# Graph attention layer followed by a top-2 mixture-of-experts feed-forward layer

A Trainium2 kernel in raw Bass, and a series of changes to it. Each change is traced through the code, then its result is given.

The first part walks 32 graphs of 256 nodes as a software pipeline: each engine runs the same sequence of ticks, and a call such as `edge_scores(k.back(2))` handles the graph that entered two ticks ago. Per graph the kernel normalises the rows, forms masked attention scores and a softmax, adds the residual, normalises again and computes gate logits; every four graphs `choose`, `count` and `place` select two experts per row and give each row a place in a DRAM table, to which gpsimd scatters it. The second part runs the expert feed-forward over tiles of 256 rows and adds the results into the output. Small rings of SBUF buffers and shared PSUM banks carry the data, and counting semaphores with thresholds computed from the graph index order all engines and DMAs.

## The inputs

The reference program's inputs, by name, type and shape:

~~~text
x: float32 [32, 256, 256]
adj: int32 [32, 256, 256]
L0_gnn_attn_w_src: float32 [256]
L0_gnn_attn_w_dst: float32 [256]
L0_gnn_attn_b: float32 [1]
L0_ffn_Wg: float32 [256, 8]
L0_ffn_bg: float32 [8]
L0_ffn_W1: float32 [8, 256, 1024]
L0_ffn_b1: float32 [8, 1024]
L0_ffn_W2: float32 [8, 1024, 256]
L0_ffn_b2: float32 [8, 256]
~~~

## The kernel

This version passes the check below. Parts that the changes do not touch are left out, as marked.

~~~python
from contextlib import ExitStack
import concourse.bass as bass
from concourse import mybir
F32 = mybir.dt.float32
F16 = mybir.dt.float16
BF16 = mybir.dt.bfloat16
I32 = mybir.dt.int32
ALU = mybir.AluOpType
ACT = mybir.ActivationFunctionType
AX = mybir.AxisListType
P = 128
GRAPHS = 32
N = 256
H = 256
E = 8
FF = 1024
RB = N // P
KT = H // P
FT = FF // P
TOKENS = GRAPHS * N
TRASH = P
TILE = 256
SUB = TILE // P
TILES = (2 * TOKENS) // TILE + E - 1
REGION = TOKENS + TILE
NULL_BASE = E * REGION
WORDS = H + 4
EPS = 1e-5
SLOPE = 0.2
BIG = 1e30
WSCALE = 256.0
U = 8
BATCH = 4
COLS = BATCH * RB
HALF = KT * FF
STAGES = 45
class At:
    def __init__(self, unit, m, o):
        self.unit, self.m, self.o = unit, m, o
        self.i = unit * m + o
    def back(self, n):
        return At(self.unit, self.m, self.o - n)
    def slot(self, n):
        return self.o % n
    def turn(self, n):
        return (self.unit // n) * self.m + self.o // n
    def within(self, n):
        return not isinstance(self.i, int) or 0 <= self.i < n
    def past(self, n):
        return not isinstance(self.i, int) or self.i >= n
def capped(value, n):
    return min(value, n) if isinstance(value, int) else value
def build_gat_moe(nc, x, adj, w_src, w_dst, attn_b, w_gate, b_gate, w1, b1, w2, b2, out):
    rows = nc.dram_tensor("expert_rows", [NULL_BASE + TILE, WORDS], F32, kind="Internal").ap()
# ... lines 55 to 60 left out
    with ctx:
        def sb(name, shape, dt):
            return ctx.enter_context(nc.sbuf_tensor(name, shape, dt))[tuple(slice(0, n) for n in shape)]
        def sem(name):
            return ctx.enter_context(nc.semaphore(name))
        ctx.enter_context(nc.allow_non_contiguous_dma(reason="a few small vectors"))
        ctx.enter_context(nc.allow_low_precision(reason="places are whole numbers below 2^24"))
        W = sb("W", [P, E * 4 * HALF], F16)
        arena_at = [4 * 4 * HALF]
        def arena(words, dt=F32):
            a = arena_at[0]
            arena_at[0] += 2 * words
            assert arena_at[0] <= E * 4 * HALF
            v = W[:, a:a + 2 * words]
            return v if dt == F16 else v.bitcast(dt)
        xb = [arena(RB * H).rearrange("p (r h) -> p r h", r=RB) for _ in range(8)]
        adjb = [arena(RB * N, I32).rearrange("p (r n) -> p r n", r=RB) for _ in range(4)]
# ... lines 78 to 168 left out
        bank = [ctx.enter_context(nc.psum_tensor(f"bank{i}", [P, 512], F32)) for i in range(4)]
        o_ps = ctx.enter_context(nc.psum_tensor("o_ps", [P, RB, 512], F32))
        bank += [None, None] + [ctx.enter_context(nc.psum_tensor(f"bank{i}", [P, 512], F32)) for i in (6, 7)]
# ... lines 172 to 204 left out
        ad_ready = sem("ad_ready")
        ad_copied = sem("ad_copied")
        diag_ready = sem("diag_ready")
        mask_ready = sem("mask_ready")
# ... lines 209 to 219 left out
        logits_ready = sem("logits_ready")
        logits_copied = sem("logits_copied")
        choose_steps = sem("choose_steps")
        prefix_ready = sem("prefix_ready")
# ... lines 224 to 245 left out
        def settle(eng, who):
            eng.sem_inc(passed[who], 1)
        CONSTS = 23
        CHOOSE = 13
        PLACE = 12
        PLAN = 18
        def ticks(eng, tick):
            for k in range(2 * U):
                tick(At(U, k // U, k % U))
            with eng.Fori(2, GRAPHS // U) as m:
                for k in range(U):
                    tick(At(U, m, k))
            for k in range(GRAPHS, STAGES):
                tick(At(U, k // U, k % U))
        SPLIT_STEPS = 2 * ((E - 2 + 1) // 2) + 1
        TURNS = (TILES - SPLIT_STEPS) // 2 - 1
# ... lines 262 to 270 left out
        def w_at(e, part):
            return (e * 4 + part) * HALF
        block = ctx.enter_context(nc.Block())
        @block.sync
        def _(sp):
            def load_x(g):
                if g.within(GRAPHS):
                    if g.past(8):
                        sp.wait_ge(x2_steps, 3 * (g.i - 7))
                    settle(sp, "sp")
                    sp.dma_start(xb[g.slot(8)], x_rows[bass.ds(g.i, 1)].rearrange("g p r h -> (g p) r h"))\
                        .then_inc(x_in[g.slot(8)], 16)
            def load_adj(g):
                if g.within(GRAPHS):
                    if g.past(4):
                        sp.wait_ge(mask_ready, g.i - 3)
                    settle(sp, "sp")
                    sp.dma_start(adjb[g.slot(4)], adj_rows[bass.ds(g.i, 1)].rearrange("g p r n -> (g p) r n"))\
                        .then_inc(adj_in[g.slot(4)], 16)
            def store_x2(g):
                if g.within(GRAPHS):
                    sp.wait_ge(x2_steps, 3 * (g.i + 1))
                    settle(sp, "sp")
                    sp.dma_start(out_rows[bass.ds(g.i, 1)].rearrange("g p r h -> (g p) r h"), x2[g.slot(4)])\
                        .then_inc(x2_stored[g.slot(4)], 16)
            def load_w(q):
                if q >= 2:
                    sp.wait_ge(w_lo, q - 1)
                src = w1_rows if q % 2 == 0 else w2_rows
                sp.dma_start(stage[q % 2][:, :].rearrange("p (k f) -> p k f", k=KT if q % 2 == 0 else FT),
                             src[q // 2]).then_inc(w_in[q % 2], 16)
            load_x(At(U, 0, 0))
# ... lines 303 to 314 left out
            def tick(k):
                store_x2(k.back(9))
                if not (isinstance(k.i, int) and k.i == 1):
                    load_adj(k.back(1))
                if not (isinstance(k.i, int) and k.i == 0):
                    load_x(k)
                if isinstance(k.i, int) and k.i == U - 1:
                    load_w(0)
                    load_w(1)
                    sp.wait_ge(vconst_done, 1)
                    sp.dma_start(out[TOKENS:TOKENS + TRASH, :], template[:, 0, 0:H]).then_inc(trash_zeroed, 16)
                if isinstance(k.i, int) and k.i == GRAPHS + 2:
                    sp.wait_ge(const_steps, CONSTS)
                    sp.dma_start(rows[NULL_BASE:NULL_BASE + TILE, :].rearrange("(s p) w -> p s w", p=P),
                                 template[:, :, :]).then_inc(padded, 16)
# ... lines 330 to 340 left out
            def step(t):
                if t.within(TILES):
# ... lines 343 to 350 left out
                    sp.dma_start(xr[t.slot(2)][:, :, :],
                                 rows[bass.ds(base, TILE), :].rearrange("(s p) w -> p s w", p=P))\
                        .then_inc(xr_in[t.slot(2)], 16)
                if isinstance(t.i, int) and t.i < E - 2:
                    load_w(2 * (t.i + 2))
                    load_w(2 * (t.i + 2) + 1)
            steps(sp, step)
        @block.gpsimd
        def _(pool):
            done = [0]
            def const(ins):
                done[0] += 1
                ins.then_inc(const_steps, 1)
                pool.wait_ge(const_steps, done[0])
# ... lines 365 to 391 left out
            const(nc.gpsimd.iota(rowbuf[:, :, H:H + 1].bitcast(I32), pattern=[[P, 2 * COLS], [0, 1]],
                                 base=-2 * BATCH * N, channel_multiplier=1))
            pool.wait_ge(vconst_done, 1)
            const(nc.gpsimd.iota(template[:, 0, H:H + 1].bitcast(I32), pattern=[[0, 1]], base=TOKENS,
# ... lines 396 to 399 left out
            def root1(g):
                if g.within(GRAPHS):
                    pool.wait_ge(stats1_steps, 4 * (g.i + 1))
                    if g.past(1):
                        pool.wait_ge(root1_steps, 2 * g.i)
                    settle(pool, "pool")
                    nc.gpsimd.tensor_tensor(var1[:, :], mv1[g.slot(2)][:, :, 1], eps[:, :], ALU.add)\
                        .then_inc(root1_steps, 1)
                    pool.wait_ge(root1_steps, 2 * g.i + 1)
                    if g.past(2):
                        pool.wait_ge(nf_ready, 2 * (g.i - 1))
                    settle(pool, "pool")
                    nc.gpsimd.tensor_tensor(rstd1[g.slot(2)][:, :], var1[:, :], minus_half[:, :], ALU.pow)\
                        .then_inc(root1_steps, 1)
            def root2(g):
                if g.within(GRAPHS):
                    pool.wait_ge(stats2_steps, 4 * (g.i + 1))
                    if g.past(1):
                        pool.wait_ge(root2_steps, 2 * g.i)
                    settle(pool, "pool")
                    nc.gpsimd.tensor_tensor(var2[:, :], mv2[g.slot(2)][:, :, 1], eps[:, :], ALU.add)\
                        .then_inc(root2_steps, 1)
                    pool.wait_ge(root2_steps, 2 * g.i + 1)
                    if g.past(2):
                        pool.wait_ge(xn_ready, 2 * (g.i - 1))
                    settle(pool, "pool")
                    nc.gpsimd.tensor_tensor(rstd2[g.slot(2)][:, :], var2[:, :], minus_half[:, :], ALU.pow)\
                        .then_inc(root2_steps, 1)
            def scatter(g):
                if g.within(GRAPHS):
                    pool.wait_ge(xn_ready, 2 * (g.i + 1))
                    pool.wait_ge(place_steps, PLACE * (g.turn(BATCH) + 1))
                    settle(pool, "pool")
                    for r in range(RB):
                        c = RB * g.slot(8) + r
                        for places in (slot_1, slot_2):
                            nc.gpsimd.indirect_dma_start(rows, bass.IndirectOffsetOnAxis(ap=places[:, c:c + 1], axis=0),
                                                         rowbuf[:, c, :], None).then_inc(scatter_done[g.slot(8)], 16)
            def free(g):
                if g.within(GRAPHS - 8):
                    pool.wait_ge(scatter_done[g.slot(8)], 64 * (g.turn(8) + 1))
                    pool.sem_inc(rows_free, 1)
            def tick(k):
                free(k.back(14))
                scatter(k.back(13))
                root1(k)
                root2(k.back(5))
            pool.sem_inc(rows_free, 8)
            ticks(pool, tick)
            for i, s in enumerate(x2_stored):
                pool.wait_ge(s, 16 * GRAPHS // 4)
            pool.wait_ge(trash_zeroed, 16)
            def step(t):
                v = t.back(2)
                if v.within(TILES):
                    pool.wait_ge(yout_ready, 2 * (v.i + 1))
                    pool.wait_ge(tok_copied, v.i + 1)
                    settle(pool, "pool")
                    for s in range(SUB):
                        nc.gpsimd.indirect_dma_start(
                            out, bass.IndirectOffsetOnAxis(ap=place_tok[v.slot(2)][:, s:s + 1], axis=0),
                            yout[v.slot(2)][:, s, :], None, compute_op=ALU.add).then_inc(added, 16)
                        pool.wait_ge(added, 16 * (SUB * v.i + s + 1))
                        settle(pool, "pool")
                if t.within(TILES):
                    pool.wait_ge(xr_in[t.slot(2)], 16 * (t.turn(2) + 1))
                    settle(pool, "pool")
                    nc.gpsimd.tensor_copy(place_tok[t.slot(2)][:, :], xr[t.slot(2)][:, :, H].bitcast(I32))\
# ... lines 468 to 470 left out
        def _(sc):
            nc_act = nc.scalar.activation
            def exps(g):
                if g.within(GRAPHS):
                    sc.wait_ge(rowmax_steps, 5 * (g.i + 1))
                    if g.past(2):
                        sc.wait_ge(probs_turned, g.i - 1)
                    for r in range(RB):
                        nc_act(e1[g.slot(2)][:, r, :], s_ps[:, r, :], ACT.Exp,
                               bias=ebias[g.slot(2)][:, 0, r:r + 1]).then_inc(exp_ready, 1)
                        nc_act(e2[g.slot(2)][:, r, :], s_ps[:, r, :], ACT.Exp,
                               bias=ebias[g.slot(2)][:, 1, r:r + 1], scale=SLOPE).then_inc(exp_ready, 1)
            def normalise(g):
                if g.within(GRAPHS):
                    sc.wait_ge(shift1_ready, g.i + 1)
                    if g.past(4):
                        sc.wait_ge(attn_ready, g.i - 3)
                    p = g.slot(2)
                    for r in range(RB):
                        nc_act(nf[g.slot(4)][:, r, 0:H], xb[g.slot(8)][:, r, :], ACT.Identity,
                               bias=shift1[p][:, r:r + 1], scale=rstd1[p][:, r:r + 1]).then_inc(nf_ready, 1)
            def copy_nfT(g):
                if g.within(GRAPHS):
                    sc.wait_ge(nfT_ready, g.i + 1)
                    if g.past(2):
                        sc.wait_ge(ad_ready, g.i - 1)
                    nc_act(nfT[g.slot(2)], nfT_ps, ACT.Copy).then_inc(nfT_copied, 1)
            def copy_probsT(g):
                if g.within(GRAPHS):
                    sc.wait_ge(probs_turned, g.i + 1)
                    if g.past(2):
                        sc.wait_ge(attn_ready, g.i - 1)
                    nc_act(probsT[g.slot(2)], probsT_ps, ACT.Copy).then_inc(probsT_ready, 1)
            def normalise2(g):
                if g.within(GRAPHS):
                    sc.wait_ge(shift2_ready, g.i + 1)
                    sc.wait_ge(rows_free, g.i + 1)
                    p = g.slot(2)
                    for r in range(RB):
                        nc_act(rowbuf[:, RB * g.slot(8) + r, 0:H], x2[g.slot(4)][:, r, :], ACT.Identity,
                               bias=shift2[p][:, r:r + 1], scale=rstd2[p][:, r:r + 1]).then_inc(xn_ready, 1)
            def copy_xnT(g):
                if g.within(GRAPHS):
                    sc.wait_ge(xnT_ready, g.i + 1)
                    if g.past(2):
                        sc.wait_ge(logits_ready, g.i - 1)
                    nc_act(xnT[g.slot(2)], xnT_ps, ACT.Copy).then_inc(xnT_copied, 1)
            def gate(b):
                sc.wait_ge(choose_steps, CHOOSE * (b + 1))
                nc_act(gate_e[:, :], gate_e[:, :], ACT.Exp).then_inc(gate_exp, 1)
            def split_hi(q):
                sc.wait_ge(w_in[q % 2], 16 * (q // 2 + 1))
                if q // 2 >= 4:
                    sc.wait_ge(plan_steps, PLAN)
                    for s in x2_stored:
                        sc.wait_ge(s, 16 * GRAPHS // 4)
                a = w_at(q // 2, 2 * (q % 2))
                nc_act(W[:, a:a + HALF], stage[q % 2][:, :], ACT.Copy, scale=WSCALE).then_inc(w_hi, 1)
            def tick(k):
                exps(k.back(3))
                normalise2(k.back(6))
                normalise(k.back(1))
                b = k.back(12)
                if k.o % BATCH == 0 and b.within(GRAPHS):
                    gate(b.turn(BATCH))
                copy_probsT(k.back(4))
                copy_nfT(k.back(1))
                copy_xnT(k.back(6))
            sc.wait_ge(const_steps, 3)
            nc_act(gate_e[:, 0:1], ones[:, 0:1], ACT.Exp).then_inc(passed["act"], 1)
            sc.wait_ge(passed["act"], 1)
            ticks(sc, tick)
            for q in range(4):
                split_hi(q)
            def x_hi(t):
                if t.within(TILES):
                    sc.wait_ge(xT_ready, t.i + 1)
                    if t.past(2):
                        sc.wait_ge(hidden_ready, 4 * (t.i - 1))
                    nc_act(xTh[t.slot(2)][:, :, :], xT_ps, ACT.Copy).then_inc(xT_hi, 1)
            def silu(t):
                if t.within(TILES):
                    e = sc.value_load(tile_expert[0:1, bass.ds(t.i, 1)], min_val=0, max_val=E - 1)
                    for j in range(4):
                        sc.wait_ge(hidden_ready, 4 * t.i + j + 1)
                        if j > 1 or t.past(1):
# ... lines 557 to 575 left out
            def step(t):
                weigh(t.back(2))
                silu(t)
                x_hi(t.back(-1))
                if isinstance(t.i, int) and t.i < E - 2:
                    split_hi(2 * (t.i + 2))
                    split_hi(2 * (t.i + 2) + 1)
            steps(sc, step)
        @block.vector
        def _(dve):
# ... lines 586 to 595 left out
            def stats1(g):
                if g.within(GRAPHS):
                    dve.wait_ge(x_in[g.slot(8)], 16 * (g.turn(8) + 1))
                    if g.past(1):
                        dve.wait_ge(stats1_steps, 4 * g.i)
                    for r in range(RB):
                        v.bn_stats(stat1[:, r, :], xb[g.slot(8)][:, r, :]).then_inc(stats1_steps, 1)
                    yield
                    dve.wait_ge(stats1_steps, 4 * g.i + 2)
                    if g.past(2):
                        dve.wait_ge(shift1_ready, g.i - 1)
                    settle(dve, "dve")
                    for r in range(RB):
                        v.bn_aggr(mv1[g.slot(2)][:, r, :], stat1[:, r, :]).then_inc(stats1_steps, 1)
            def stats2(g):
                if g.within(GRAPHS):
                    dve.wait_ge(x2_steps, 3 * (g.i + 1))
                    if g.past(1):
                        dve.wait_ge(stats2_steps, 4 * g.i)
                    for r in range(RB):
                        v.bn_stats(stat2[:, r, :], x2[g.slot(4)][:, r, :]).then_inc(stats2_steps, 1)
                    yield
                    dve.wait_ge(stats2_steps, 4 * g.i + 2)
                    if g.past(2):
                        dve.wait_ge(shift2_ready, g.i - 1)
                    settle(dve, "dve")
                    for r in range(RB):
                        v.bn_aggr(mv2[g.slot(2)][:, r, :], stat2[:, r, :]).then_inc(stats2_steps, 1)
            def shifts1(g):
                if g.within(GRAPHS):
                    dve.wait_ge(root1_steps, 2 * (g.i + 1))
                    if g.past(2):
                        dve.wait_ge(nf_ready, 2 * (g.i - 1))
                    p = g.slot(2)
                    v.scalar_tensor_tensor(out=shift1[p][:, :], in0=mv1[p][:, :, 0], scalar=-1.0, in1=rstd1[p][:, :],
                                           op0=ALU.mult, op1=ALU.mult).then_inc(shift1_ready, 1)
            def shifts2(g):
                if g.within(GRAPHS):
                    dve.wait_ge(root2_steps, 2 * (g.i + 1))
                    if g.past(2):
                        dve.wait_ge(xn_ready, 2 * (g.i - 1))
                    p = g.slot(2)
                    v.scalar_tensor_tensor(out=shift2[p][:, :], in0=mv2[p][:, :, 0], scalar=-1.0, in1=rstd2[p][:, :],
                                           op0=ALU.mult, op1=ALU.mult).then_inc(shift2_ready, 1)
            def mask(g):
                if g.within(GRAPHS):
                    dve.wait_ge(adj_in[g.slot(4)], 16 * (g.turn(4) + 1))
                    if g.past(2):
                        dve.wait_ge(scores_ready, g.i - 1)
                    v.tensor_tensor(noedge[g.slot(2)], adjb[g.slot(4)], minus_eye[:, :, :], ALU.is_equal)\
                        .then_inc(mask_ready, 1)
            def copy_ad(g):
                if g.within(GRAPHS):
                    dve.wait_ge(ad_ready, g.i + 1)
                    v.tensor_tensor(ad[g.slot(2)][:, :, :], ad_ps, ad_bias[:, :, :], ALU.add).then_inc(ad_copied, 1)
            def spread(g):
                if g.within(GRAPHS):
                    dve.wait_ge(ad_copied, g.i + 1)
                    if g.past(2):
                        dve.wait_ge(scores_ready, g.i - 1)
                    v.tensor_tensor(diag[g.slot(2)], ident[:, :].unsqueeze(1).to_broadcast((P, RB, P)),
                                    ad[g.slot(2)][:, :, 1:2].to_broadcast((P, RB, P)), ALU.mult)\
                        .then_inc(diag_ready, 1)
            def row_max(g):
                if g.within(GRAPHS):
                    a = ad[g.slot(2)][:, :, 0]
                    done = 5 * g.i
                    dve.wait_ge(ad_copied, g.i + 1)
                    dve.wait_ge(scores_ready, g.i + 1)
                    v.tensor_reduce(rmax[:, :], s_ps, AX.X, ALU.max).then_inc(rowmax_steps, 1)
                    yield
                    dve.wait_ge(rowmax_steps, done + 1)
                    v.tensor_tensor(rz[:, :], rmax[:, :], a, ALU.add).then_inc(rowmax_steps, 1)
                    yield
                    dve.wait_ge(rowmax_steps, done + 2)
                    v.scalar_tensor_tensor(out=rm[:, :], in0=rz[:, :], scalar=SLOPE, in1=rz[:, :],
                                           op0=ALU.mult, op1=ALU.max).then_inc(rowmax_steps, 1)
                    yield
                    dve.wait_ge(rowmax_steps, done + 3)
                    if g.past(2):
                        dve.wait_ge(exp_ready, 4 * (g.i - 1))
                    v.tensor_tensor(ebias[g.slot(2)][:, 0, :], a, rm[:, :], ALU.subtract)\
                        .then_inc(rowmax_steps, 1)
                    v.scalar_tensor_tensor(out=ebias[g.slot(2)][:, 1, :], in0=a, scalar=SLOPE, in1=rm[:, :],
                                           op0=ALU.mult, op1=ALU.subtract).then_inc(rowmax_steps, 1)
            def join(g):
                if g.within(GRAPHS):
                    dve.wait_ge(exp_ready, 4 * (g.i + 1))
                    p = g.slot(2)
                    v.tensor_tensor(e1[p], e1[p], e2[p], ALU.max).then_inc(probs_ready, 1)
            def residual(g):
                if g.within(GRAPHS):
                    dve.wait_ge(attn_ready, g.i + 1)
                    if g.past(1):
                        dve.wait_ge(x2_steps, 3 * g.i)
                    v.reciprocal(rinv[:, :], o_ps[:, :, H]).then_inc(x2_steps, 1)
                    yield
                    dve.wait_ge(x2_steps, 3 * g.i + 1)
                    if g.past(4):
                        dve.wait_ge(x2_stored[g.slot(4)], 16 * g.turn(4))
                        dve.wait_ge(xn_ready, 2 * (g.i - 3))
                    for r in range(RB):
                        v.scalar_tensor_tensor(out=x2[g.slot(4)][:, r, :], in0=o_ps[:, r, 0:H], scalar=rinv[:, r:r + 1],
                                               in1=xb[g.slot(8)][:, r, :], op0=ALU.mult, op1=ALU.add)\
                            .then_inc(x2_steps, 1)
            def copy_logits(g):
                if g.within(GRAPHS):
                    dve.wait_ge(logits_ready, g.i + 1)
                    c = RB * g.slot(BATCH)
                    v.tensor_tensor(lg[:, c:c + RB, :], lg_ps, bg_sb[:, :, :], ALU.add).then_inc(logits_copied, 1)
            def over_experts(a):
                return a.unsqueeze(2).to_broadcast((P, COLS, E))
            def choose(b):
                flat = lambda t: t[:, :, :].rearrange("p c e -> p (c e)")
                done = CHOOSE * b
                dve.wait_ge(logits_copied, BATCH * (b + 1))
                v.tensor_reduce(top1[:, :], lg[:, :, :], AX.X, ALU.max).then_inc(choose_steps, 1)
                yield
                dve.wait_ge(choose_steps, done + 1)
                v.tensor_tensor(hit[:, :, :], lg[:, :, :], over_experts(top1[:, :]), ALU.is_equal)\
                    .then_inc(choose_steps, 1)
                yield
                dve.wait_ge(choose_steps, done + 2)
                v.tensor_tensor(hit[:, :, :], hit[:, :, :], rank[:, :, :], ALU.mult).then_inc(choose_steps, 1)
                yield
                dve.wait_ge(choose_steps, done + 3)
                v.tensor_reduce(rank1[:, :], hit[:, :, :], AX.X, ALU.max).then_inc(choose_steps, 1)
                yield
                dve.wait_ge(choose_steps, done + 4)
                v.tensor_tensor(first[:, :, :], rank[:, :, :], over_experts(rank1[:, :]), ALU.is_equal)\
                    .then_inc(choose_steps, 1)
                yield
                dve.wait_ge(choose_steps, done + 5)
                v.scalar_tensor_tensor(out=flat(lg2), in0=flat(first), scalar=-BIG, in1=flat(lg),
                                       op0=ALU.mult, op1=ALU.add).then_inc(choose_steps, 1)
                yield
                dve.wait_ge(choose_steps, done + 6)
                v.tensor_reduce(top2[:, :], lg2[:, :, :], AX.X, ALU.max).then_inc(choose_steps, 1)
                yield
                dve.wait_ge(choose_steps, done + 7)
                v.tensor_tensor(hit[:, :, :], lg2[:, :, :], over_experts(top2[:, :]), ALU.is_equal)\
                    .then_inc(choose_steps, 1)
                yield
                dve.wait_ge(choose_steps, done + 8)
                v.tensor_tensor(hit[:, :, :], hit[:, :, :], rank[:, :, :], ALU.mult).then_inc(choose_steps, 1)
                yield
                dve.wait_ge(choose_steps, done + 9)
                v.tensor_reduce(rank2[:, :], hit[:, :, :], AX.X, ALU.max).then_inc(choose_steps, 1)
                yield
                dve.wait_ge(choose_steps, done + 10)
                v.tensor_tensor(second[:, :, :], rank[:, :, :], over_experts(rank2[:, :]), ALU.is_equal)\
                    .then_inc(choose_steps, 1)
                v.tensor_tensor(gate_e[:, :], top2[:, :], top1[:, :], ALU.subtract).then_inc(choose_steps, 1)
                yield
                dve.wait_ge(choose_steps, done + 12)
                v.tensor_tensor(sel[:, :, :], first[:, :, :], second[:, :, :], ALU.add).then_inc(choose_steps, 1)
            def place(b, half):
                mine = slice(half * COLS, (half + 1) * COLS)
                done = PLACE * b
                def after(n):
                    dve.wait_ge(place_steps, done + n)
                dve.wait_ge(prefix_ready, b + 1)
                dve.wait_ge(choose_steps, CHOOSE * (b + 1))
                v.tensor_tensor(slot_f[:, :, :], pre_ps, free_at[:, :].unsqueeze(1).to_broadcast((P, COLS, E)),
                                ALU.add).then_inc(place_steps, 1)
                dve.wait_ge(gate_exp, b + 1)
                v.tensor_scalar(gate_w1[:, :], gate_e[:, :], 1.0, None, ALU.add).then_inc(place_steps, 1)
                after(1)
                v.tensor_tensor(slot_s[0][:, :, :], slot_f[:, :, :], first[:, :, :], ALU.mult)\
                    .then_inc(place_steps, 1)
                v.tensor_tensor(slot_s[1][:, :, :], slot_f[:, :, :], second[:, :, :], ALU.mult)\
                    .then_inc(place_steps, 1)
                after(2)
                v.reciprocal(gate_w1[:, :], gate_w1[:, :]).then_inc(place_steps, 1)
                after(4)
                v.tensor_reduce(slot_1[:, mine], slot_s[0][:, :, :], AX.X, ALU.add).then_inc(place_steps, 1)
                v.tensor_reduce(slot_2[:, mine], slot_s[1][:, :, :], AX.X, ALU.add).then_inc(place_steps, 1)
                after(5)
                v.tensor_tensor(rowbuf[:, mine, H + 1], gate_e[:, :], gate_w1[:, :], ALU.mult)\
                    .then_inc(place_steps, 1)
                v.tensor_tensor(free_at[:, :], tot_ps, free_at[:, :], ALU.add).then_inc(place_steps, 1)
                v.tensor_copy(rowbuf[:, mine, H + 3], rank1[:, :]).then_inc(place_steps, 1)
                v.tensor_scalar(rowbuf[:, mine, H].bitcast(I32), rowbuf[:, mine, H].bitcast(I32),
                                2 * BATCH * N, None, ALU.add).then_inc(place_steps, 1)
                after(8)
                v.tensor_tensor(rowbuf[:, mine, H + 2], gate_w1[:, :], rowbuf[:, mine, H + 1], ALU.subtract)\
                    .then_inc(place_steps, 1)
                after(PLACE)
            def go_on(steps):
                next(steps, None)
            def tick(k):
                b = k.back(11)
                choice = choose(b.turn(BATCH)) if k.o % BATCH == 3 and b.within(GRAPHS) else iter(())
                peak, first_norm = row_max(k.back(3)), stats1(k)
                second_norm, sum_up_x2 = stats2(k.back(5)), residual(k.back(5))
                copy_logits(k.back(8))
                go_on(peak)
                go_on(choice)
                go_on(first_norm)
                go_on(choice)
                go_on(peak)
                shifts2(k.back(6))
                shifts1(k.back(1))
                go_on(peak)
                go_on(choice)
                go_on(first_norm)
                go_on(peak)
                go_on(choice)
                copy_ad(k.back(2))
                go_on(sum_up_x2)
                go_on(choice)
                spread(k.back(2))
                go_on(choice)
                go_on(sum_up_x2)
                go_on(choice)
                mask(k.back(1))
                go_on(choice)
                go_on(second_norm)
                go_on(choice)
                join(k.back(3))
                go_on(choice)
                go_on(second_norm)
                for _ in choice:
                    pass
                b = k.back(12)
                if k.o % BATCH == 0 and b.within(GRAPHS):
                    place(b.turn(BATCH), (b.o // BATCH) % 2)
            ticks(dve, tick)
            n = [0]
            def link(ins):
                n[0] += 1
                ins.then_inc(plan_steps, 1)
                dve.wait_ge(plan_steps, n[0])
            def over_tiles(a, width):
                return a.unsqueeze(1).to_broadcast((P, TILES, width))
            link(v.tensor_copy(region_end[:, :], free_at[:, :]))
            link(v.tensor_tensor(tiles_f[:, :], free_at[:, :], coef[:, 0:E], ALU.subtract))
            link(v.tensor_scalar(cnt_i[:, :], tiles_f[:, :], float(TILE - 1), None, ALU.add))
            link(v.tensor_scalar(tiles_i[:, :], cnt_i[:, :], TILE.bit_length() - 1, None, ALU.logical_shift_right))
            link(v.tensor_scalar(tiles_f[:, :], tiles_i[:, :], 1.0, None, ALU.max))
            link(v.tensor_tensor_scan(tile_end[:, :], ones[:, 0:E], tiles_f[:, :], 0.0, ALU.mult, ALU.add))
            link(v.tensor_tensor(tiles_f[:, :], tile_end[:, :], tiles_f[:, :], ALU.subtract))
            link(v.scalar_tensor_tensor(out=coef[:, 0:E], in0=tiles_f[:, :], scalar=-float(TILE), in1=coef[:, 0:E],
                                        op0=ALU.mult, op1=ALU.add))
# ... lines 840 to 853 left out
            def split_lo(q):
                dve.wait_ge(w_hi, q + 1)
                a = w_at(q // 2, 2 * (q % 2))
                v.scalar_tensor_tensor(out=W[:, a + HALF:a + 2 * HALF], in0=stage[q % 2][:, :], scalar=WSCALE,
                                       in1=W[:, a:a + HALF], op0=ALU.mult, op1=ALU.subtract).then_inc(w_lo, 1)
            for q in range(4):
                split_lo(q)
            def x_lo(t):
                if t.within(TILES):
                    dve.wait_ge(xT_hi, t.i + 1)
                    v.tensor_tensor(xTl[t.slot(2)][:, :, :], xT_ps, xTh[t.slot(2)][:, :, :], ALU.subtract)\
                        .then_inc(xT_lo, 1)
# ... lines 866 to 886 left out
            def weights(t):
                if t.within(TILES):
                    r = xr[t.slot(2)]
                    dve.wait_ge(xr_in[t.slot(2)], 16 * (t.turn(2) + 1))
                    if t.past(1):
                        dve.wait_ge(weight_steps, 2 * t.i)
# ... lines 893 to 901 left out
            def step(t):
# ... lines 903 to 905 left out
                weights(t)
                if isinstance(t.i, int) and t.i < E - 2:
                    split_lo(2 * (t.i + 2))
                    split_lo(2 * (t.i + 2) + 1)
            steps(dve, step)
        @block.tensor
        def _(pe):
# ... lines 913 to 916 left out
            def turn_nf(g):
                if g.within(GRAPHS):
                    pe.wait_ge(nf_ready, 2 * (g.i + 1))
                    if g.past(1):
                        pe.wait_ge(nfT_copied, g.i)
                    for r in range(RB):
                        for k in range(KT):
                            ins = tp(nfT_ps[:, k, r * P:(r + 1) * P], nf[g.slot(4)][:, r, k * P:(k + 1) * P],
                                     ident[:, :])
                    ins.then_inc(nfT_ready, 1)
            def attend(g):
                if g.within(GRAPHS):
                    pe.wait_ge(probsT_ready, g.i + 1)
                    if g.past(1):
                        pe.wait_ge(x2_steps, 3 * g.i)
                    for r in range(RB):
                        for j in range(RB):
                            ins = mm(o_ps[:, r, 0:H + 1], probsT[g.slot(2)][:, j, r * P:(r + 1) * P],
                                     nf[g.slot(4)][:, j, 0:H + 1], start=(j == 0), stop=(j == RB - 1))
                    ins.then_inc(attn_ready, 1)
            def node_scores(g):
                if g.within(GRAPHS):
                    pe.wait_ge(nfT_copied, g.i + 1)
                    if g.past(1):
                        pe.wait_ge(ad_copied, g.i)
                    if g.past(6):
                        pe.wait_ge(logits_copied, g.i - 5)
                    for r in range(RB):
                        for k in range(KT):
                            ins = mm(ad_ps[:, r, :], nfT[g.slot(2)][:, k, r * P:(r + 1) * P], w_sd[:, k, :],
                                     start=(k == 0), stop=(k == KT - 1))
                    ins.then_inc(ad_ready, 1)
            def edge_scores(g):
                if g.within(GRAPHS):
                    pe.wait_ge(diag_ready, g.i + 1)
                    pe.wait_ge(mask_ready, g.i + 1)
                    if g.past(1):
                        pe.wait_ge(exp_ready, 4 * g.i)
                    for j in range(RB):
                        mm(s_ps[:, :, j * P:(j + 1) * P], ones[:, :],
                           diag[g.slot(2)][:, j, :].unsqueeze(1).to_broadcast((P, RB, P)), start=(j == 0), stop=False)
                    mm(s_ps, minus_big[:, :], noedge[g.slot(2)], start=False, stop=True).then_inc(scores_ready, 1)
            def turn_probs(g):
                if g.within(GRAPHS):
                    pe.wait_ge(probs_ready, g.i + 1)
                    if g.past(1):
                        pe.wait_ge(probsT_ready, g.i)
                    for r in range(RB):
                        for j in range(RB):
                            ins = tp(probsT_ps[:, j, r * P:(r + 1) * P], e1[g.slot(2)][:, r, j * P:(j + 1) * P],
                                     ident[:, :])
                    ins.then_inc(probs_turned, 1)
            def turn_xn(g):
                if g.within(GRAPHS):
                    pe.wait_ge(xn_ready, 2 * (g.i + 1))
                    if g.past(1):
                        pe.wait_ge(xnT_copied, g.i)
                    for r in range(RB):
                        for k in range(KT):
                            ins = tp(xnT_ps[:, k, r * P:(r + 1) * P],
                                     rowbuf[:, RB * g.slot(8) + r, k * P:(k + 1) * P], ident[:, :])
                    ins.then_inc(xnT_ready, 1)
            def gate_logits(g):
                if g.within(GRAPHS):
                    pe.wait_ge(xnT_copied, g.i + 1)
                    pe.wait_ge(ad_copied, capped(g.i + 6, GRAPHS))
                    if g.past(1):
                        pe.wait_ge(logits_copied, g.i)
                    for r in range(RB):
                        for k in range(KT):
                            ins = mm(lg_ps[:, r, :], xnT[g.slot(2)][:, k, r * P:(r + 1) * P], wg_sb[:, k, :],
                                     start=(k == 0), stop=(k == KT - 1))
                    ins.then_inc(logits_ready, 1)
            def count(b):
                pe.wait_ge(choose_steps, CHOOSE * (b + 1))
                mm(pre_ps, before[:, :], sel[:, :, :], start=True, stop=False)
                for c in range(COLS - 1):
                    mm(pre_ps[:, c + 1:COLS, :], ones_bf[:, :],
                       sel[:, c:c + 1, :].to_broadcast((P, COLS - 1 - c, E)), start=False, stop=(c == COLS - 2))
                for c in range(COLS):
                    ins = mm(tot_ps, ones_bf[:, :], sel[:, c, :], start=(c == 0), stop=(c == COLS - 1))
                ins.then_inc(prefix_ready, 1)
            def tick(k):
                attend(k.back(5))
                node_scores(k.back(2))
                turn_probs(k.back(4))
                turn_nf(k.back(1))
                edge_scores(k.back(2))
                turn_xn(k.back(6))
                b = k.back(12)
                if k.o % BATCH == 0 and b.within(GRAPHS):
                    count(b.turn(BATCH))
                gate_logits(k.back(7))
            ticks(pe, tick)
            def turn_x(t):
                if t.within(TILES):
                    pe.wait_ge(xr_in[t.slot(2)], 16 * (t.turn(2) + 1))
                    if t.past(1):
                        pe.wait_ge(xT_lo, t.i)
                    for s in range(SUB):
                        for k in range(KT):
                            ins = tp(xT_ps[:, k, s * P:(s + 1) * P], xr[t.slot(2)][:, s, k * P:(k + 1) * P],
                                     ident[:, :])
                    ins.then_inc(xT_ready, 1)
            def hidden(t):
                if t.within(TILES):
                    e = pe.value_load(tile_expert[0:1, bass.ds(t.i, 1)], min_val=0, max_val=E - 1)
                    pe.wait_ge(xT_lo, t.i + 1)
                    if isinstance(t.i, int) and t.i < E:
                        pe.wait_ge(w_lo, 2 * (t.i + 1))
                    for j in range(4):
# ... lines 1028 to 1057 left out
            def step(t):
                hidden(t)
                turn_x(t.back(-1))
                result(t.back(1))
            steps(pe, step)
_INS = ["x", "adj", "L0_gnn_attn_w_src", "L0_gnn_attn_w_dst", "L0_gnn_attn_b", "L0_ffn_Wg", "L0_ffn_bg",
        "L0_ffn_W1", "L0_ffn_b1", "L0_ffn_W2", "L0_ffn_b2"]
def kernel(**inputs):
# ... lines 1066 to 1071 left out
    for name in _INS:
        a = _np.ascontiguousarray(inputs[name])
        arrays[f"in_{name}_dram"] = a
        args.append(nc.dram_tensor(f"in_{name}_dram", a.shape, _mybir.dt.from_np(a.dtype), kind="ExternalInput").ap())
    out = nc.dram_tensor("out_0_dram", (TOKENS + TRASH, H), F32, kind="ExternalOutput").ap()
# ... lines 1077 to 1080 left out
~~~

## The check

Each version is built for the chip and then run in the instruction-level simulator with its race detector on. The run must end, and the outputs must be finite and agree with the reference within bounds. A version can fail by a data race (a PSUM bank conflict among them), a semaphore race, a deadlock, NaN or inf, wrong values, a read of memory that it has not written, or a refusal by the build. The simulator fills memory that was never written with NaN and refuses most reads of bytes that still belong to an earlier tile.

## Change 1, to the kernel above

~~~diff
--- before.py
+++ after.py
@@ -33,7 +33,7 @@
 BATCH = 4
 COLS = BATCH * RB
 HALF = KT * FF
-STAGES = 45
+STAGES = 46
 class At:
     def __init__(self, unit, m, o):
         self.unit, self.m, self.o = unit, m, o
@@ -440,10 +440,10 @@
                     pool.wait_ge(scatter_done[g.slot(8)], 64 * (g.turn(8) + 1))
                     pool.sem_inc(rows_free, 1)
             def tick(k):
-                free(k.back(14))
-                scatter(k.back(13))
+                free(k.back(15))
+                scatter(k.back(14))
                 root1(k)
-                root2(k.back(5))
+                root2(k.back(6))
             pool.sem_inc(rows_free, 8)
             ticks(pool, tick)
             for i, s in enumerate(x2_stored):
@@ -528,14 +528,14 @@
                 nc_act(W[:, a:a + HALF], stage[q % 2][:, :], ACT.Copy, scale=WSCALE).then_inc(w_hi, 1)
             def tick(k):
                 exps(k.back(3))
-                normalise2(k.back(6))
+                b = k.back(13)
+                if k.o % BATCH == 1 and b.within(GRAPHS):
+                    gate(b.turn(BATCH))
+                copy_xnT(k.back(8))
+                copy_probsT(k.back(4))
                 normalise(k.back(1))
-                b = k.back(12)
-                if k.o % BATCH == 0 and b.within(GRAPHS):
-                    gate(b.turn(BATCH))
-                copy_probsT(k.back(4))
+                normalise2(k.back(7))
                 copy_nfT(k.back(1))
-                copy_xnT(k.back(6))
             sc.wait_ge(const_steps, 3)
             nc_act(gate_e[:, 0:1], ones[:, 0:1], ACT.Exp).then_inc(passed["act"], 1)
             sc.wait_ge(passed["act"], 1)
@@ -784,41 +784,38 @@
             def go_on(steps):
                 next(steps, None)
             def tick(k):
-                b = k.back(11)
-                choice = choose(b.turn(BATCH)) if k.o % BATCH == 3 and b.within(GRAPHS) else iter(())
+                b = k.back(12)
+                choice = choose(b.turn(BATCH)) if k.o % BATCH == 0 and b.within(GRAPHS) else iter(())
                 peak, first_norm = row_max(k.back(3)), stats1(k)
-                second_norm, sum_up_x2 = stats2(k.back(5)), residual(k.back(5))
-                copy_logits(k.back(8))
+                second_norm, sum_up_x2 = stats2(k.back(6)), residual(k.back(6))
+                go_on(sum_up_x2)
+                shifts1(k.back(1))
                 go_on(peak)
+                go_on(sum_up_x2)
+                go_on(peak)
+                copy_ad(k.back(2))
+                go_on(peak)
+                shifts2(k.back(7))
+                go_on(peak)
+                copy_logits(k.back(9))
+                go_on(choice)
+                spread(k.back(2))
                 go_on(choice)
                 go_on(first_norm)
                 go_on(choice)
-                go_on(peak)
-                shifts2(k.back(6))
-                shifts1(k.back(1))
-                go_on(peak)
+                go_on(second_norm)
                 go_on(choice)
                 go_on(first_norm)
-                go_on(peak)
                 go_on(choice)
-                copy_ad(k.back(2))
-                go_on(sum_up_x2)
-                go_on(choice)
-                spread(k.back(2))
-                go_on(choice)
-                go_on(sum_up_x2)
+                go_on(second_norm)
                 go_on(choice)
                 mask(k.back(1))
                 go_on(choice)
-                go_on(second_norm)
-                go_on(choice)
                 join(k.back(3))
-                go_on(choice)
-                go_on(second_norm)
                 for _ in choice:
                     pass
-                b = k.back(12)
-                if k.o % BATCH == 0 and b.within(GRAPHS):
+                b = k.back(13)
+                if k.o % BATCH == 1 and b.within(GRAPHS):
                     place(b.turn(BATCH), (b.o // BATCH) % 2)
             ticks(dve, tick)
             n = [0]
@@ -939,8 +936,8 @@
                     pe.wait_ge(nfT_copied, g.i + 1)
                     if g.past(1):
                         pe.wait_ge(ad_copied, g.i)
-                    if g.past(6):
-                        pe.wait_ge(logits_copied, g.i - 5)
+                    if g.past(8):
+                        pe.wait_ge(logits_copied, g.i - 7)
                     for r in range(RB):
                         for k in range(KT):
                             ins = mm(ad_ps[:, r, :], nfT[g.slot(2)][:, k, r * P:(r + 1) * P], w_sd[:, k, :],
@@ -997,16 +994,16 @@
                     ins = mm(tot_ps, ones_bf[:, :], sel[:, c, :], start=(c == 0), stop=(c == COLS - 1))
                 ins.then_inc(prefix_ready, 1)
             def tick(k):
+                turn_probs(k.back(4))
+                node_scores(k.back(2))
+                b = k.back(13)
+                if k.o % BATCH == 1 and b.within(GRAPHS):
+                    count(b.turn(BATCH))
+                turn_xn(k.back(8))
+                gate_logits(k.back(9))
                 attend(k.back(5))
-                node_scores(k.back(2))
-                turn_probs(k.back(4))
+                edge_scores(k.back(2))
                 turn_nf(k.back(1))
-                edge_scores(k.back(2))
-                turn_xn(k.back(6))
-                b = k.back(12)
-                if k.o % BATCH == 0 and b.within(GRAPHS):
-                    count(b.turn(BATCH))
-                gate_logits(k.back(7))
             ticks(pe, tick)
             def turn_x(t):
                 if t.within(TILES):
~~~

The change moves the second-norm, routing and scatter stages later by one or two ticks, reorders the scalar, vector and tensor engines' ticks, and alters `node_scores`' wait on `logits_copied`. Two things are to be checked: whether `gate_logits`' wait for `g.i + 6` on `ad_copied` covers the latest `node_scores` issued before it, and whether the reordered ticks leave no cycle of waits between the engines.

`copy_ad` reads `ad_ps`, written by `node_scores`; `copy_logits` reads `lg_ps`, written by `gate_logits`. Each writer also waits on the other's copy without touching the other's buffer, so the code fences the two as one PSUM bank. The new tick issues `node_scores(k.back(2))` before `gate_logits(k.back(9))`, so at `gate_logits` of graph g the scores of g+7 are already issued, and only `ad_copied` at g+8 covers their copy. The line still asks `capped(g.i + 6, GRAPHS)`; `node_scores` of g+7 itself waits for g+7, one short.

In tick 9 `node_scores` of graph 7 raises `ad_ready` to 8 and `copy_ad` reads the bank. `gate_logits` of graph 0 passes with `ad_copied` at 7 and `xnT_copied` at 1, and writes it. The Trainium skill's "PSUM — Partial Sum Buffer" makes that a collision even on disjoint columns.

The ticks close no cycle: on the tensor engine `attend`, `edge_scores` and `turn_nf` ask for same-tick work that needs no tensor-engine call behind them; the engine's other calls ask for earlier ticks.

Verdict: it fails with a data race.

Result: the version failed with a data race.

~~~text
PsumBankConflict: PSUM bank conflict (core 0): DVE READ(bank7) and the earlier PE WRITE(bank7) both use PSUM bank 7, partitions 0-31, and nothing orders them: the earlier instruction is PE instruction #138 and engine DVE is only synchronized with PE instructions through #130. Two engines may not access one 2048-byte PSUM bank within the same 32-partition quadrant at the same time, reads included and whether or not their bytes overlap (here partitions 0-127 on PE and 0-127 on DVE): the bank is one single-ported RAM per partition and the hardware does not arbitrate. On trn2 the NEFF runs to completion and NRT reports TRAINIUM_NC_ERROR_TYPE_PSUM_COLLISION (NRT_EXEC_COMPLETED_WITH_ERR, code 1004), a colliding read can return corrupted data and a colliding Activation or DVE write is mostly dropped; measured for every pairing of a PE write, an Activation read or write and a DVE read or write in one block, clean across quadrants and across banks. Order the two with a semaphore wait, or put them on different banks. (neuron-cc's scheduler fences such pairs, in a pass concourse does not run; Tile serializes the accesses to each PSUM bank.)
[cut]
~~~

## Change 2, to the kernel above

~~~diff
--- before.py
+++ after.py
@@ -33,7 +33,7 @@
 BATCH = 4
 COLS = BATCH * RB
 HALF = KT * FF
-STAGES = 45
+STAGES = 46
 class At:
     def __init__(self, unit, m, o):
         self.unit, self.m, self.o = unit, m, o
@@ -440,10 +440,10 @@
                     pool.wait_ge(scatter_done[g.slot(8)], 64 * (g.turn(8) + 1))
                     pool.sem_inc(rows_free, 1)
             def tick(k):
-                free(k.back(14))
-                scatter(k.back(13))
+                free(k.back(15))
+                scatter(k.back(14))
                 root1(k)
-                root2(k.back(5))
+                root2(k.back(6))
             pool.sem_inc(rows_free, 8)
             ticks(pool, tick)
             for i, s in enumerate(x2_stored):
@@ -528,14 +528,14 @@
                 nc_act(W[:, a:a + HALF], stage[q % 2][:, :], ACT.Copy, scale=WSCALE).then_inc(w_hi, 1)
             def tick(k):
                 exps(k.back(3))
-                normalise2(k.back(6))
+                b = k.back(13)
+                if k.o % BATCH == 1 and b.within(GRAPHS):
+                    gate(b.turn(BATCH))
+                copy_xnT(k.back(8))
+                copy_probsT(k.back(4))
                 normalise(k.back(1))
-                b = k.back(12)
-                if k.o % BATCH == 0 and b.within(GRAPHS):
-                    gate(b.turn(BATCH))
-                copy_probsT(k.back(4))
+                normalise2(k.back(7))
                 copy_nfT(k.back(1))
-                copy_xnT(k.back(6))
             sc.wait_ge(const_steps, 3)
             nc_act(gate_e[:, 0:1], ones[:, 0:1], ACT.Exp).then_inc(passed["act"], 1)
             sc.wait_ge(passed["act"], 1)
@@ -784,12 +784,22 @@
             def go_on(steps):
                 next(steps, None)
             def tick(k):
-                b = k.back(11)
-                choice = choose(b.turn(BATCH)) if k.o % BATCH == 3 and b.within(GRAPHS) else iter(())
+                b = k.back(12)
+                choice = choose(b.turn(BATCH)) if k.o % BATCH == 0 and b.within(GRAPHS) else iter(())
                 peak, first_norm = row_max(k.back(3)), stats1(k)
-                second_norm, sum_up_x2 = stats2(k.back(5)), residual(k.back(5))
-                copy_logits(k.back(8))
+                second_norm, sum_up_x2 = stats2(k.back(6)), residual(k.back(6))
+                go_on(sum_up_x2)
+                shifts1(k.back(1))
                 go_on(peak)
+                go_on(sum_up_x2)
+                go_on(peak)
+                copy_ad(k.back(2))
+                go_on(peak)
+                shifts2(k.back(7))
+                go_on(peak)
+                copy_logits(k.back(9))
+                go_on(choice)
+                spread(k.back(2))
                 go_on(choice)
                 go_on(first_norm)
                 go_on(choice)
@@ -810,15 +820,11 @@
                 go_on(choice)
                 mask(k.back(1))
                 go_on(choice)
-                go_on(second_norm)
-                go_on(choice)
                 join(k.back(3))
-                go_on(choice)
-                go_on(second_norm)
                 for _ in choice:
                     pass
-                b = k.back(12)
-                if k.o % BATCH == 0 and b.within(GRAPHS):
+                b = k.back(13)
+                if k.o % BATCH == 1 and b.within(GRAPHS):
                     place(b.turn(BATCH), (b.o // BATCH) % 2)
             ticks(dve, tick)
             n = [0]
@@ -939,8 +945,8 @@
                     pe.wait_ge(nfT_copied, g.i + 1)
                     if g.past(1):
                         pe.wait_ge(ad_copied, g.i)
-                    if g.past(6):
-                        pe.wait_ge(logits_copied, g.i - 5)
+                    if g.past(8):
+                        pe.wait_ge(logits_copied, g.i - 7)
                     for r in range(RB):
                         for k in range(KT):
                             ins = mm(ad_ps[:, r, :], nfT[g.slot(2)][:, k, r * P:(r + 1) * P], w_sd[:, k, :],
@@ -979,7 +985,7 @@
             def gate_logits(g):
                 if g.within(GRAPHS):
                     pe.wait_ge(xnT_copied, g.i + 1)
-                    pe.wait_ge(ad_copied, capped(g.i + 6, GRAPHS))
+                    pe.wait_ge(ad_copied, capped(g.i + 8, GRAPHS))
                     if g.past(1):
                         pe.wait_ge(logits_copied, g.i)
                     for r in range(RB):
@@ -997,16 +1003,16 @@
                     ins = mm(tot_ps, ones_bf[:, :], sel[:, c, :], start=(c == 0), stop=(c == COLS - 1))
                 ins.then_inc(prefix_ready, 1)
             def tick(k):
+                turn_probs(k.back(4))
+                node_scores(k.back(2))
+                b = k.back(13)
+                if k.o % BATCH == 1 and b.within(GRAPHS):
+                    count(b.turn(BATCH))
+                turn_xn(k.back(8))
+                gate_logits(k.back(9))
                 attend(k.back(5))
-                node_scores(k.back(2))
-                turn_probs(k.back(4))
+                edge_scores(k.back(2))
                 turn_nf(k.back(1))
-                edge_scores(k.back(2))
-                turn_xn(k.back(6))
-                b = k.back(12)
-                if k.o % BATCH == 0 and b.within(GRAPHS):
-                    count(b.turn(BATCH))
-                gate_logits(k.back(7))
             ticks(pe, tick)
             def turn_x(t):
                 if t.within(TILES):
~~~

The change moves the later stages back by one or two ticks, adjusts the `ad_copied` and `logits_copied` waits, and edits parts of the vector engine's tick. Two things are to be checked: whether `shifts1`, `shifts2`, `copy_ad` and `spread` each run exactly once per graph, and whether `stats2` is advanced through both its parts so that `root2`'s wait on `stats2_steps` is met.

The edited vector tick calls `shifts1(k.back(1))` twice: after the first `go_on(sum_up_x2)`, and again in the kept lines behind `shifts2(k.back(6))`. `copy_ad` and `spread` also stand twice. In tick 1 both `shifts1` calls mean graph 0: each waits for 2 on `root1_steps` and writes `shift1[0]`. Between them only `stats1(1)` is live; it waits on `x_in` and for 4 on `stats1_steps`, increments of tick 0. No wait covers the first write's `shift1_ready`, and the Trainium skill's "VectorE: DVE Perf Modes" lets an instruction that is not held start before earlier ones finish. The two writes are unordered.

Their values are equal, so those bytes would survive on a chip. The doubled count does harm: `shift1_ready` reaches 2 and releases `normalise` of graph 1 before `shift1[1]` is written.

`second_norm` is created, but no `go_on(second_norm)` remains. `stats2_steps` stays 0 while `root2` of graph 0 waits for 4, a second fault. It lies in gpsimd's tick 6; the double write comes in tick 1.

Verdict: it fails with a data race.

Result: the version failed with a data race.

~~~text
RaceCondition: Single-core race (core 0)
WRITE(shift1_0) without proper synchronization with prior op WRITE(shift1_0) which is DVE instruction #9, but this WRITE is only synchronized with DVE instructions through #8.
Prior Instruction I-3709 : DVE TensorScalarPtr wait:S[root1_steps]>=2 out=[dt.float32@shift1_0_set:[[2, 128], [1, 2]]] in=[dt.float32@mv1_0_set:[[4, 128], [2, 2]], -1, dt.float32@rstd1_0_set:[[2, 128], [1, 2]]] op0=AluOpType.mult reverse0=False op1=AluOpType.mult reverse1=False apply_transpose=False is_tensor_scalar_addr=False is_scalar_tensor_tensor=True is_tensor_tensor_scan=False negate_second_output=False  update:S[shift1_ready]++1
[cut]
~~~

## Change 3, to the kernel above

~~~diff
--- before.py
+++ after.py
@@ -33,7 +33,7 @@
 BATCH = 4
 COLS = BATCH * RB
 HALF = KT * FF
-STAGES = 45
+STAGES = 46
 class At:
     def __init__(self, unit, m, o):
         self.unit, self.m, self.o = unit, m, o
@@ -528,14 +528,14 @@
                 nc_act(W[:, a:a + HALF], stage[q % 2][:, :], ACT.Copy, scale=WSCALE).then_inc(w_hi, 1)
             def tick(k):
                 exps(k.back(3))
-                normalise2(k.back(6))
+                b = k.back(13)
+                if k.o % BATCH == 1 and b.within(GRAPHS):
+                    gate(b.turn(BATCH))
+                copy_xnT(k.back(8))
+                copy_probsT(k.back(4))
                 normalise(k.back(1))
-                b = k.back(12)
-                if k.o % BATCH == 0 and b.within(GRAPHS):
-                    gate(b.turn(BATCH))
-                copy_probsT(k.back(4))
+                normalise2(k.back(7))
                 copy_nfT(k.back(1))
-                copy_xnT(k.back(6))
             sc.wait_ge(const_steps, 3)
             nc_act(gate_e[:, 0:1], ones[:, 0:1], ACT.Exp).then_inc(passed["act"], 1)
             sc.wait_ge(passed["act"], 1)
@@ -784,41 +784,38 @@
             def go_on(steps):
                 next(steps, None)
             def tick(k):
-                b = k.back(11)
-                choice = choose(b.turn(BATCH)) if k.o % BATCH == 3 and b.within(GRAPHS) else iter(())
+                b = k.back(12)
+                choice = choose(b.turn(BATCH)) if k.o % BATCH == 0 and b.within(GRAPHS) else iter(())
                 peak, first_norm = row_max(k.back(3)), stats1(k)
-                second_norm, sum_up_x2 = stats2(k.back(5)), residual(k.back(5))
-                copy_logits(k.back(8))
+                second_norm, sum_up_x2 = stats2(k.back(6)), residual(k.back(6))
+                go_on(sum_up_x2)
+                shifts1(k.back(1))
                 go_on(peak)
+                go_on(sum_up_x2)
+                go_on(peak)
+                copy_ad(k.back(2))
+                go_on(peak)
+                shifts2(k.back(7))
+                go_on(peak)
+                copy_logits(k.back(9))
+                go_on(choice)
+                spread(k.back(2))
                 go_on(choice)
                 go_on(first_norm)
                 go_on(choice)
-                go_on(peak)
-                shifts2(k.back(6))
-                shifts1(k.back(1))
-                go_on(peak)
+                go_on(second_norm)
                 go_on(choice)
                 go_on(first_norm)
-                go_on(peak)
                 go_on(choice)
-                copy_ad(k.back(2))
-                go_on(sum_up_x2)
-                go_on(choice)
-                spread(k.back(2))
-                go_on(choice)
-                go_on(sum_up_x2)
+                go_on(second_norm)
                 go_on(choice)
                 mask(k.back(1))
                 go_on(choice)
-                go_on(second_norm)
-                go_on(choice)
                 join(k.back(3))
-                go_on(choice)
-                go_on(second_norm)
                 for _ in choice:
                     pass
-                b = k.back(12)
-                if k.o % BATCH == 0 and b.within(GRAPHS):
+                b = k.back(13)
+                if k.o % BATCH == 1 and b.within(GRAPHS):
                     place(b.turn(BATCH), (b.o // BATCH) % 2)
             ticks(dve, tick)
             n = [0]
@@ -939,8 +936,8 @@
                     pe.wait_ge(nfT_copied, g.i + 1)
                     if g.past(1):
                         pe.wait_ge(ad_copied, g.i)
-                    if g.past(6):
-                        pe.wait_ge(logits_copied, g.i - 5)
+                    if g.past(8):
+                        pe.wait_ge(logits_copied, g.i - 7)
                     for r in range(RB):
                         for k in range(KT):
                             ins = mm(ad_ps[:, r, :], nfT[g.slot(2)][:, k, r * P:(r + 1) * P], w_sd[:, k, :],
@@ -979,7 +976,7 @@
             def gate_logits(g):
                 if g.within(GRAPHS):
                     pe.wait_ge(xnT_copied, g.i + 1)
-                    pe.wait_ge(ad_copied, capped(g.i + 6, GRAPHS))
+                    pe.wait_ge(ad_copied, capped(g.i + 8, GRAPHS))
                     if g.past(1):
                         pe.wait_ge(logits_copied, g.i)
                     for r in range(RB):
@@ -997,16 +994,16 @@
                     ins = mm(tot_ps, ones_bf[:, :], sel[:, c, :], start=(c == 0), stop=(c == COLS - 1))
                 ins.then_inc(prefix_ready, 1)
             def tick(k):
-                attend(k.back(5))
                 node_scores(k.back(2))
                 turn_probs(k.back(4))
+                turn_xn(k.back(8))
+                gate_logits(k.back(9))
+                attend(k.back(5))
                 turn_nf(k.back(1))
                 edge_scores(k.back(2))
-                turn_xn(k.back(6))
-                b = k.back(12)
-                if k.o % BATCH == 0 and b.within(GRAPHS):
+                b = k.back(13)
+                if k.o % BATCH == 1 and b.within(GRAPHS):
                     count(b.turn(BATCH))
-                gate_logits(k.back(7))
             ticks(pe, tick)
             def turn_x(t):
                 if t.within(TILES):
~~~

The change delays the second-norm and routing stages on the scalar, vector and tensor engines, reorders their ticks, adjusts two waits, and leaves gpsimd's tick as it was. Two things are to be checked: whether gpsimd's `scatter(k.back(13))` and `root2(k.back(5))` can wait for the later `place` and `stats2` without a deadlock, and whether the `ad_copied` and `logits_copied` thresholds match the new distance between `node_scores` and `gate_logits`.

gpsimd's tick k calls `scatter(k.back(13))`, `root1(k)`, `root2(k.back(5))`. For graph 4B the scatter falls in tick 4B+13, whose last vector call is `place` of batch B; the `count` and `gate` it needs wait on `choose` of tick 4B+12. To get there the other engines ask gpsimd for `root1` of k-1, `root2` of k-7 and, for `normalise2(k.back(7))`, `free` of k-15: all from ticks before k. `root2` of k-5 waits for `stats2` in vector tick k+1, behind `shifts1` of graph k. The `root1(k)` which that needs stands before `root2` on gpsimd and uses `stats1(k)` of vector tick k. No circle closes.

`node_scores(k.back(2))` precedes `gate_logits(k.back(9))`, so scores through graph g+7 are issued, and `capped(g.i + 8, GRAPHS)` counts exactly their copies. `copy_ad` stands before `copy_logits` in the vector tick, so that wait is met. When `node_scores` of g runs, the latest `gate_logits` is g-8; `g.i - 7` counts its copy, first needed at graph 8. Both thresholds match. In the reordered tensor tick `gate_logits`, `attend`, `turn_nf` and `edge_scores` ask for same-tick work of the other engines, and none of that work needs a tensor-engine call behind the one that waits.

Verdict: it passes the check.

Result: the version passed the check.

## Change 4, to the kernel above

~~~diff
--- before.py
+++ after.py
@@ -939,8 +939,8 @@
                     pe.wait_ge(nfT_copied, g.i + 1)
                     if g.past(1):
                         pe.wait_ge(ad_copied, g.i)
-                    if g.past(6):
-                        pe.wait_ge(logits_copied, g.i - 5)
+                    if g.past(8):
+                        pe.wait_ge(logits_copied, g.i - 7)
                     for r in range(RB):
                         for k in range(KT):
                             ins = mm(ad_ps[:, r, :], nfT[g.slot(2)][:, k, r * P:(r + 1) * P], w_sd[:, k, :],
~~~

The change makes `node_scores` wait for two fewer graphs on `logits_copied`, and begin that wait at graph 8 instead of graph 6. Two things are to be checked: whether `copy_logits` of the latest issued `gate_logits` has finished reading `lg_ps` before `node_scores` writes any PSUM bank it shares with `ad_ps`, and whether graphs 6 and 7 are ordered by some other wait.

`node_scores(k.back(2))` stands second in the tensor engine's tick and `gate_logits(k.back(7))` last. `node_scores` of graph g, in tick g+2, therefore follows `gate_logits` of g-6, whose copy is done at `logits_copied` g-5; the new line asks g-7. The wait for `ad_copied` at g reaches `copy_ad` of g-1 in vector tick g+1, behind `copy_logits` of g-7, still one graph short. Each writer waits on the other's copy without touching its buffer, so the code fences `ad_ps` and `lg_ps` as one PSUM bank.

Graphs 6 and 7 now have no `logits_copied` wait. `gate_logits` of graph 0 ends tick 7, and `copy_logits` of graph 0 stands in vector tick 8. In tensor tick 8 `attend` of graph 3 needs `probsT_ready` 4 and `x2_steps` 9, and `node_scores` of graph 6 needs `nfT_copied` 7 and `ad_copied` 6: all made in tick 7.

Its matmuls write `ad_ps` while the vector engine reads `lg_ps`. The Trainium skill's "PSUM — Partial Sum Buffer" calls that pairing a collision, whatever the columns.

Verdict: it fails with a data race.

Result: the version failed with a data race.

~~~text
PsumBankConflict: PSUM bank conflict (core 0): DVE READ(bank7) and the earlier PE WRITE(bank7) both use PSUM bank 7, partitions 0-31, and nothing orders them: the earlier instruction is PE instruction #119 and engine DVE is only synchronized with PE instructions through #111. Two engines may not access one 2048-byte PSUM bank within the same 32-partition quadrant at the same time, reads included and whether or not their bytes overlap (here partitions 0-127 on PE and 0-127 on DVE): the bank is one single-ported RAM per partition and the hardware does not arbitrate. On trn2 the NEFF runs to completion and NRT reports TRAINIUM_NC_ERROR_TYPE_PSUM_COLLISION (NRT_EXEC_COMPLETED_WITH_ERR, code 1004), a colliding read can return corrupted data and a colliding Activation or DVE write is mostly dropped; measured for every pairing of a PE write, an Activation read or write and a DVE read or write in one block, clean across quadrants and across banks. Order the two with a semaphore wait, or put them on different banks. (neuron-cc's scheduler fences such pairs, in a pass concourse does not run; Tile serializes the accesses to each PSUM bank.)
[cut]
~~~
